# A change to a kernel

A Trainium2 kernel in raw Bass. Each change is traced through the code before it is run; then its result is given, and at the end why.

## The inputs

From the reference program:

~~~python
kernel_name = 'mk_macaron_d1_jaxref_r4_7b093c'
~~~

The reference program's inputs, by name, type and shape:

~~~text
L0_attn_hidden_states: float32 [4, 2048, 256]
L0_attn_Wq: float32 [256, 256]
L0_attn_Wk: float32 [256, 256]
L0_attn_Wv: float32 [256, 256]
L0_attn_Wo: float32 [256, 256]
L0_attn_W1: float32 [256, 128]
L0_attn_b1: float32 [128]
L0_attn_W2: float32 [128, 256]
L0_attn_b2: float32 [256]
L0_ffn_router_w: float32 [16, 256]
L0_ffn_router_bias: float32 [16]
L0_ffn_up_proj: float32 [16, 256, 128]
L0_ffn_gate_proj: float32 [16, 256, 128]
L0_ffn_down_proj: float32 [16, 128, 256]
L0_ffn_sh_gate: float32 [256, 256]
L0_ffn_sh_up: float32 [256, 256]
L0_ffn_sh_down: float32 [256, 256]
~~~

## The kernel

This version passes the check below. Parts that the changes do not touch are left out, as marked.

~~~python
from contextlib import ExitStack
import concourse.bass as bass
from concourse import mybir
F32 = mybir.dt.float32
F32R = mybir.dt.float32r
BF16 = mybir.dt.bfloat16
I32 = mybir.dt.int32
U32 = mybir.dt.uint32
U16 = mybir.dt.uint16
ALU = mybir.AluOpType
ACT = mybir.ActivationFunctionType
AX = mybir.AxisListType
ds = bass.ds
P = 128
B, S, D = 4, 2048, 256
# ... lines 16 to 20 left out
PB = TB // 2
PARTS = {0: ((0, 1, 2), (3,)), 1: ((0, 1), (2,), (3,))}
def part_of(layer, b):
    return next(n for n, p in enumerate(PARTS[layer]) if b in p)
# ... lines 25 to 43 left out
    def __init__(self, sem, per=1, head=4):
        self.sem, self.per, self.head = sem, per, head
# ... lines 46 to 49 left out
def steps(eng, n, todo, spans=None, end=None, head=None, between=None, tail=None):
    last = max(lag for lag, _ in todo)
    head = head or (last + NS - 1) // NS * NS
# ... lines 53 to 75 left out
    for i in range(first, n + last):
# ... lines 77 to 79 left out
def macaron_kernel(nc, x_in, wq, wk, wv, wo, w1, b1, w2, b2, rw_t, rbias, up, gate, down,
                   shg_t, shu_t, shd_t, out, plan):
    ctx = ExitStack()
    with ctx:
        def sb(name, shape, dt=F32):
            return ctx.enter_context(nc.sbuf_tensor(name, shape, dt))
        def signal(name, per=1, head=4):
            return Signal(ctx.enter_context(nc.semaphore(name)), per, head)
# ... lines 88 to 132 left out
        gath = sb("gathered_results", [P, 2, 2, 2, D])
        last_gath = [xn[:, 2:4], sb("gathered_last_results", [P, 2, 2, D])]
# ... lines 135 to 169 left out
        cm = sb("compressed_transposed", [P, KC, 2, CK])
        rw = cm[:, :, 0, 0:NE]
        mx = sb("score_maxima", [P, 2, P])
        mt = sb("score_maxima_transposed", [P, 2 * P], F32R)
        bst = sb("bn_stats", [P, PB, 2, 6])
        lnd = sb("mean_difference", [P, PB, 2])
        lnm = sb("mean", [P, PB, 2])
        lnv = sb("variance", [P, PB, 2])
        lnw = sb("variance_of_halves", [P, PB, 2])
        rstd = sb("rstd", [P, PB, 2])
        lnb = sb("minus_mean_by_deviation", [P, PB, 2])
        rsq = sb("rsqrt_steps", [P, PB, 2])
        logits = sb("logits", [P, NS, 2, NE])
        cmask = flat(logits[:])[:, 0:P]
        top = sb("top_values", [P, TB, 8])
        topi = sb("top_indices", [P, TB, 8], U32)
        topf = sb("top_indices_float", [P, 2, TB])
        pair_work = xa_four.rearrange("p a b c -> p (a b c)")
        expert_work = pair_work[:, 2 * NE * TB:5 * NE * TB]
        onehot = pair_work[:, 0:2 * NE * TB].rearrange("p (k e t) -> p k e t", k=2, e=NE)
        rank, tot, incl = (expert_work[:, n * NE * TB:(n + 1) * NE * TB].rearrange("p (e t) -> p e t", e=NE) for n in range(3))
        place_one = [(k_h, k_l)[n // 4].rearrange("p a b -> p (a b)")[:, (n % 4) * P:(n % 4 + 1) * P] for n in range(BUILT)]
        page_one = [q_h.rearrange("p a b c -> p (a b c)")[:, n * P:(n + 1) * P] for n in range(BUILT)]
        pagef = sb("page_of_choice", [P, 2, TB])
        placef = sb("place_in_page_of_choice", [P, 2, TB])
        listed_f = sb("rows_of_slots_float", [P, 2 * max(LARGEST)])
        listed = sb("rows_of_slots", [P, 2 * EA], U32)
        listed_w = sb("rows_of_slots_work", [P, 2 * max(LARGEST)])
        owner = sb("expert_of_page", [P, 1])
        passed = sb("experts_before_page", [P, 1])
        beyond = sb("page_beyond_expert", [P, NE])
        picked = sb("picked", [P, NE, TB], BF16)
        fresh = sb("fresh_slots_of_expert", [P, NE])
        fresh_in = sb("fresh_slots_up_to_expert", [P, NE])
        step_up = sb("fresh_page_minus_open_page", [P, NE])
        filled = sb("minus_free_slots_of_expert", [P, NE])
        open_end = sb("end_of_open_page", [P, NE])
        taken = sb("slots_taken", [P, 1])
        slotf = sb("slot_float", [P, 2, TB])
        slot = sb("slot", [P, B, 2, TB], U32)
        wexp = sb("weight_exp", [P, 3, TB])
        wts = sb("weights", [P, B, 2, TB])
        inv = sb("inverted_sums", [P, 2 * 2 * P // 32, 2])
        table = sb("experts_of_four_pairs", [1, EA // 4], I32)
        bank = [ctx.enter_context(nc.psum_tensor(f"bank{i}", [P, 512], F32)) for i in range(8)]
        weights_in = signal("weights_in", 16, 0)
        raw_in = [signal(f"raw_in{i}", 16, 0) for i in range(4)]
        raw_split = signal("raw_split", 2, 4)
        router_split = signal("router_split", 2, 0)
        consts = signal("constants_ready", 1, 0)
        gp_step = signal("gpsimd_constant_steps", 1, 0)
        phase_done = {e: signal(f"phase_done_{e}", 1, 0) for e in ("pe", "act", "dve")}
        rows_in = [signal(f"rows_in{i}", 16, 0) for i in range(NS)]
        token_in = [signal(f"token_rows_in{i}", 16, 0) for i in range(PB)]
        token_stored = [signal(f"token_sums_stored{i}", 16, 0) for i in range(PB)]
        outs_stored = [signal(f"results_stored{i}", 16, 0) for i in range(NS)]
        ln_stats = signal("ln_stats", 2)
        ln_small = signal("ln_small_steps", LN_STEPS)
        ln_rows = signal("ln_rows_normalised", 2)
        tr_pe = signal("rows_transposed")
        tr_high = signal("transposed_high_split")
        tr_low = signal("transposed_low_split")
        logits_pe = signal("logits_multiplied")
        logits_dve = signal("logits_evacuated")
        chosen = signal("logits_chosen_steps", 5)
        gu_pe = signal("shared_gate_up_multiplied", 2)
        gu_tanh = signal("shared_tanh", 2)
        gu_hid = signal("shared_hidden", 2)
        dn_pe = signal("shared_down_multiplied")
        t_out = signal("token_sums_ready")
        route = signal("route_steps", 1, 0)
        route_pe = signal("ranks_counted", 1, 0)
        words_pe = signal("page_experts_packed", 1, 0)
        route_act = signal("route_exp", 1, 0)
        routed = signal("slots_ready", 1, 0)
        table_ready = signal("expert_table_ready", 1, 0)
        placed = signal("places_ready", 1, 0)
        built = signal("place_and_page_built", 2, 0)
        inverted = signal("slots_inverted", 1, BUILT)
        list_step = signal("rows_of_slots_steps", 3, 0)
        list_ready = signal("rows_of_slots_ready", 1, 0)
        norm_stored = [signal(f"normalised_rows_stored{i}", 16, 0) for i in range(NS)]
        slots_in = [signal(f"slot_rows_in{i}", 32, 0) for i in range(NS)]
        gathered = [signal(f"gathered{i}", 64, 0) for i in range(2)]
        last_in = [signal(f"last_results_in{i}", 64, 0) for i in range(2)]
        last_out = signal("last_rows", 4)
        finals_in = [signal(f"final_results_gathered{i}", 64, 0) for i in range(PB)]
        e_tr = signal("slot_rows_transposed")
        e_high = signal("slot_high_split")
        e_low = signal("slot_low_split")
        e_gu = signal("expert_gate_up_multiplied")
        e_tanh = signal("expert_tanh")
        e_hid = signal("expert_hidden", 1)
        e_htr = signal("expert_hidden_transposed")
        e_ht = signal("expert_hidden_evacuated")
        e_dn = signal("expert_down_multiplied")
        e_out = signal("expert_rows_ready")
        sums_in = [signal(f"partial_sums_in{i}", 16, 0) for i in range(2)]
        sums_stored = [signal(f"layer_stored{i}", 16, 0) for i in range(2)]
        c_out = signal("combined_rows", 4)
        a_tr = signal("attention_rows_transposed")
        a_high = signal("attention_high_split")
        a_low = signal("attention_low_split")
        a_q = signal("queries_multiplied")
        a_qh = signal("queries_high_split", 2)
        a_ql = signal("queries_low_split", 2)
        a_mtr = signal("maxima_transposed")
        a_mt = signal("maxima_evacuated")
        a_den = signal("sums_inverted", 3)
        a_norm = signal("heads_normalised")
        a_wo = signal("output_multiplied")
        a_out = signal("attention_sums_ready")
        x_sm = signal("cross_scores", 4)
        x_mx = signal("cross_maxima", 4)
        x_st = signal("cross_scores_transposed", 4)
        x_exp = signal("cross_exp", 4)
        x_pv = signal("cross_values_steps", 4)
        s_xf = signal("context_evacuated")
        s_kv = signal("context_keys_values_multiplied", 2)
        s_kh = signal("context_keys_high")
        s_kl = signal("context_keys_low")
        s_va = signal("context_values_evacuated")
        s_h = signal("compress_hidden_multiplied")
        s_hc = signal("compress_relu")
        s_hm = signal("compress_summed")
        s_cp = signal("compress_multiplied")
        s_cm = signal("compressed_evacuated")
        s_ckv = signal("compressed_keys_values_multiplied", 2)
        s_ckh = signal("compressed_keys_high")
        s_ckl = signal("compressed_keys_low")
        s_vc = signal("compressed_values_evacuated")
        s_sm = signal("self_scores", 12)
        s_mx = signal("self_maxima", 12)
        s_st = signal("self_scores_transposed", H)
        s_exp = signal("self_exp", H)
        s_pv = signal("self_values_steps", H)
        attn_in = signal("attention_weights_in", 16, 0)
        parity_step = signal("head_parity_steps", 2, 0)
        count = {"T": 0, "E": 0, "C": 0, "R": 0, "A": 0}
        all_pairs = 0
        phases = []
        groups = combined = tables = starts = 0
        stored_of = {}
        for n, (kind, layer, b, last) in enumerate(plan):
            ph = {"kind": kind, "layer": layer, "b": b, "n": n, "ring": all_pairs}
            ph["ln"] = count["T"] + count["A"]
            ph["e_before"] = count["E"]
            ph["tokens_before"] = count["R"]
            ph["combined"] = combined
            if kind == "E":
                ph.update(e=count["E"], r=n, parts=[])
                for part in b:
                    batches = PARTS[layer][part]
                    first = sum(part_pairs(p) for p in PARTS[layer][:part])
                    ph["parts"].append({"n": part, "batches": batches, "pairs": part_pairs(batches), "first": first,
                                        "table": sum(len(PARTS[q]) for q in range(layer)) + part + 1,
                                        "lists": sum(len(PARTS[q]) for q in range(layer)) + part + 1})
                    all_pairs += part_pairs(batches)
                    count["E"] += part_pairs(batches)
                    for q in batches:
                        stored_of[layer, q] = all_pairs
                ph["pairs"] = sum(p["pairs"] for p in ph["parts"])
                ph["first"] = ph["parts"][0]["first"]
            else:
                part = part_of(layer, b)
                ph.update(par=b % 2, r=count["R"], start=PARTS[layer][part][0] == b, end=PARTS[layer][part][-1] == b,
                          first=sum(part_pairs(p) for p in PARTS[layer][:part]), table=tables, part=part)
            if kind == "T":
# ... lines 338 to 343 left out
            elif kind == "A":
                ph.update(a=count["A"], c=count["C"])
                count["C"] += PB
                count["A"] += PB
# ... lines 348 to 351 left out
            ph["last"] = []
            for q in last:
                ph["last"].append({"b": q, "l": combined})
# ... lines 355 to 357 left out
            ph["joined"] = bool(kind == "T" and n and phases[-1]["kind"] == "A" and not phases[-1]["last"])
            groups += {"T": 3 if ph["chained"] or ph["joined"] else 2, "A": PB // 2 + 1}.get(kind, 0)
            phases.append(ph)
        for ph in phases:
            after = phases[ph["n"] + 1] if ph["n"] + 1 < len(phases) else {"kind": ""}
            ph["opens"] = after if after["kind"] == "A" or after["kind"] == "T" and after["joined"] else None
            ph["next"] = phases[ph["n"] + 1] if ph["kind"] == "T" and phases[ph["n"] + 1]["kind"] == "T" else None
            ph["hosts"] = None
            if ph["kind"] == "T" and ph["b"]:
                ph["hosts"] = next(q for q in phases if q["kind"] == "T" and (q["layer"], q["b"]) == (ph["layer"], ph["b"] - 1))
            if ph["kind"] == "E" and any(B - 1 in p["batches"] for p in ph["parts"]):
                ph["hosts"] = next(q for q in phases if q["kind"] == "T" and (q["layer"], q["b"]) == (ph["layer"], B - 1))
        def inverse_width(ph):
            return 2 * part_pairs(range(PARTS[ph["layer"]][ph["part"]].index(ph["b"]) + 1))
# ... lines 372 to 375 left out
        LN_GROUPS = {"T": ((0, 2), (2, PB)), "A": ((0, 1), (1, 2)) + tuple((i, i + 2) for i in range(2, PB, 2))}
# ... lines 377 to 386 left out
        def _(sp):
# ... lines 388 to 405 left out
            def load_sum(ph, n):
                last, l = ph["last"][n // PB], ph["last"][0]["l"] + n
# ... lines 408 to 411 left out
                sp.dma_start(last_x[:, n % 2], acc_v[last["b"] * PB + n % PB]).then_inc(sums_in[n % 2].sem, 16)
            def store_sum(ph, n):
                last, l = ph["last"][n // PB], ph["last"][0]["l"] + n
                sp.wait_ge(last_out.sem, last_out.done(l))
                sp.dma_start(out_v[last["b"] * PB + n % PB], last_x[:, n % 2]).then_inc(sums_stored[n % 2].sem, 16)
# ... lines 417 to 421 left out
            def load_tokens(ph, pairs):
                src, first = acc_v if ph["layer"] else x_v, ph["b"] * PB
# ... lines 424 to 463 left out
            for ph in phases:
                if ph["kind"] == "A":
                    for sig in token_stored:
                        sp.wait_ge(sig.sem, 16 * ph["tokens_before"])
# ... lines 468 to 482 left out
                for sig in token_stored:
                    sp.wait_ge(sig.sem, 16 * ph["tokens_before"])
                if ph["kind"] == "T":
                    tokens(ph)
                elif ph["kind"] == "A":
                    for i in range(NS, PB):
                        load_rows(ph, i, i % NS)
                    if ph["last"]:
                        load_sum(ph, 0)
                        load_sum(ph, 1)
                    for i in range(PB - 1):
# ... lines 494 to 497 left out
                        if ph["last"]:
# ... lines 499 to 505 left out
                    if ph["last"]:
                        for n in (2 * PB - 2, 2 * PB - 1):
                            store_sum(ph, n)
                elif ph["kind"] == "E" and ph["last"]:
                    load_sum(ph, 0)
                    load_sum(ph, 1)
                    for n in range(PB):
                        store_sum(ph, n)
                        if n + 2 < PB:
                            load_sum(ph, n + 2)
                elif ph["kind"] == "C":
                    for i in range(PB):
                        sp.dma_start(ring[:, i], acc_v[ph["b"] * PB + i]).then_inc(token_in[i].sem, 16)
                    for i in range(PB):
                        sp.wait_ge(c_out.sem, c_out.done(ph["c"] + i))
                        sp.dma_start(out_v[ph["b"] * PB + i], ring[:, i]).then_inc(token_stored[i].sem, 16)
            for s in range(NS):
                sp.wait_ge(outs_stored[s].sem, all_pairs * (16 // NS))
            for sig in token_stored:
                sp.wait_ge(sig.sem, 16 * (count["R"] + 1))
        @block.gpsimd
        def _(gp):
            def made(ins):
                ins.then_inc(gp_step.sem, 1)
                made.n += 1
                gp.wait_ge(gp_step.sem, made.n)
            made.n = 0
            gp.sem_inc(raw_split.sem, raw_split.head * raw_split.per)
            made(gp.memset(ident[:], 0.0))
            made(gp.affine_select(out=ident[:], in_=ident[:], compare_op=ALU.not_equal, fill=1.0, base=0,
                                  pattern=[[-1, P]], channel_multiplier=1))
            gp.memset(ones_b[:], 1.0).then_inc(consts.sem, 1)
            made(gp.memset(ones_f[:], 1.0))
            made(gp.memset(below[:], 1.0))
            made(gp.affine_select(out=below[:], in_=below[:], compare_op=ALU.is_gt, fill=0.0, base=0,
                                  pattern=[[1, P]], channel_multiplier=-1))
            made(gp.memset(restart[:], 1.0))
            made(gp.memset(restart[:, :, 0:1], 0.0))
            made(gp.iota(iota_i, pattern=[[1, P]], base=0, channel_multiplier=0))
            made(gp.tensor_copy(iota_f[:], iota_i))
            made(gp.iota(page_i, pattern=[[0, 1]], base=0, channel_multiplier=P))
            made(gp.tensor_copy(page_start[:], page_i))
            made(gp.iota(token_i, pattern=[[P, TB]], base=1, channel_multiplier=1))
            made(gp.tensor_copy(token_f[:], token_i))
            made(gp.memset(digits[:], 0.0))
            for k in range(4):
                made(gp.affine_select(out=digits[:], in_=digits[:], compare_op=ALU.not_equal, fill=float(NE ** k), base=-k,
                                      pattern=[[-4, 32]], channel_multiplier=1))
            made(gp.tensor_copy(ident_b[:], ident[:]))
            made(gp.memset(mask_q[:], MASKED))
            made(gp.affine_select(out=mask_q[:], in_=mask_q[:], compare_op=ALU.is_gt, fill=0.0, base=0,
                                  pattern=[[1, P]], channel_multiplier=-1))
            made(gp.memset(mask_k[:], MASKED))
            made(gp.affine_select(out=mask_k[:], in_=mask_k[:], compare_op=ALU.is_gt, fill=0.0, base=0,
                                  pattern=[[-1, P]], channel_multiplier=1))
            for g in range(4):
                r = slice(32 * g, 32 * g + 32)
                made(gp.tensor_scalar(minus[r].rearrange("p (h k) -> p h k", h=4),
                                      ident[r, 32 * g:32 * g + 4].unsqueeze(2).broadcast_to([32, 4, CK]),
                                      -1.0, None, ALU.mult))
            made(gp.memset(mx[:], 0.0))
            made(gp.memset(va[:], 0.0))
            made(gp.memset(vc[:], 0.0))
            made(gp.memset(sumk[:], 0.0))
            made(gp.memset(sumk[:, 0, 0:HD], 1.0))
            made(gp.memset(sumk[:, 1, HD:2 * HD], 1.0))
            made(gp.memset(sumc[:], 0.0))
            made(gp.memset(sumc[0:CK, 0, :], 1.0))
            made(gp.memset(sumc[CK:P, 1, :], 1.0))
            made(gp.memset(cmask, 1.0))
            made(gp.memset(cmask.rearrange("p (g m r) -> p g m r", m=2, r=HD)[:, :, 1, :], 0.0))
            made(gp.tensor_tensor(cmask, cmask, ident[:], ALU.mult))
            gp.wait_ge(weights_in.sem, 16 * 3)
            gp.tensor_copy(rw_h, rw).then_inc(router_split.sem, 1)
            gp.wait_ge(router_split.sem, 1)
            gp.tensor_tensor(rw_l, rw, rw_h.bitcast(F32), ALU.subtract).then_inc(router_split.sem, 1)
            loads = [1, 1] + [2] * NE + [1]
            for k in range(NE + 3):
                e = k - 2
                gp.wait_ge(raw_in[k % 4].sem, 16 * sum(loads[k % 4:k + 1:4]))
                hi, lo = (sg_h[:, k], sg_l[:, k]) if k < 2 else (eg_h[:, e], eg_l[:, e]) if e < NE else (wq_h[:], wq_l[:])
                gp.tensor_copy(hi, raw[:, k % 4]).then_inc(raw_split.sem, 1)
                gp.wait_ge(raw_split.sem, raw_split.done(k, 1))
                gp.tensor_tensor(lo, raw[:, k % 4], hi.bitcast(F32), ALU.subtract).then_inc(raw_split.sem, 1)
            def results_stored(layer, b):
                for s in range(NS):
                    gp.wait_ge(outs_stored[s].sem, stored_of[layer, b] * (16 // NS))
            def gather_pair(into, sig, layer, b, i):
                part = part_of(layer, b)
                for t in range(2):
                    for k in range(2):
                        gp.indirect_dma_start(
                            into[:, t, k, :], None, ys[part],
                            bass.IndirectOffsetOnAxis(ap=slot[:, b, k, 2 * i + t:2 * i + t + 1], axis=0))\
                            .then_inc(sig.sem, 16)
            def last_pair(ph, n):
                last, l = ph["last"][n // PB], ph["last"][0]["l"] + n
                if n % PB == 0:
                    results_stored(1, last["b"])
                if n == 0:
                    gp.wait_ge(phase_done["pe"].sem, ph["n"])
                    for s in range(NS):
                        gp.wait_ge(norm_stored[s].sem, 32 * ph["tokens_before"])
# ... lines 609 to 620 stand in the diff
                if ph["last"] and b == PB:
                    for n in range(PB, PB * len(ph["last"])):
                        last_pair(ph, n)
            def gather_all(ph):
                results_stored(1, ph["b"])
                gp.wait_ge(phase_done["pe"].sem, ph["n"])
                for i in range(PB):
                    for t in range(2):
                        for k in range(2):
                            gp.indirect_dma_start(
                                final_rows[:, i, t, k, :], None, ys[ph["part"]],
                                bass.IndirectOffsetOnAxis(ap=slot[:, ph["b"], k, 2 * i + t:2 * i + t + 1], axis=0))\
                                .then_inc(finals_in[i].sem, 16)
            def slot_rows(ph):
                for s in range(NS):
                    gp.wait_ge(token_stored[s].sem, 16 * ph["tokens_before"])
                    gp.wait_ge(norm_stored[s].sem, 32 * ph["tokens_before"])
                first = 0
                begin = ph["pairs"] - 2 * PB + NS
                for part in ph["parts"]:
                    gp.wait_ge(list_ready.sem, part["lists"])
                    for i in range(first, first + part["pairs"]):
                        gp.wait_ge(e_tr.sem, e_tr.freed(ph["e"] + i, NS))
                        for t in range(2):
                            page = 2 * (ph["first"] + i) + t
                            gp.indirect_dma_start(rows[:, i % NS, t, :], None, norm_d,
                                                  bass.IndirectOffsetOnAxis(ap=listed[:, page:page + 1], axis=0))\
                                .then_inc(slots_in[i % NS].sem, 16)
                        if ph["last"] and i >= begin and i % 2 == 0:
                            last_pair(ph, (i - begin) // 2)
                    first += part["pairs"]
                if ph["last"]:
                    for n in range((ph["pairs"] - begin) // 2, PB):
                        last_pair(ph, n)
            def build(ph, n):
                g, t, k = ph["r"] * INVERSE + n, n // 2, n % 2
                width = inverse_width(ph)
                gp.wait_ge(inverted.sem, inverted.freed(g, BUILT))
                gp.tensor_scalar(place_one[n % BUILT], iota_f[:], placef[:, k, t:t + 1], None, ALU.is_equal)\
                    .then_inc(built.sem, 1)
                gp.tensor_scalar(page_one[n % BUILT][:, 0:width], iota_f[:, 0:width], pagef[:, k, t:t + 1],
                                 token_f[:, t:t + 1], ALU.is_equal, ALU.mult).then_inc(built.sem, 1)
            for ph in phases:
                if ph["opens"] and ph["kind"] != "A":
                    if ph["kind"] == "E":
                        slot_rows(ph)
                    gather(ph["opens"], 0, 2)
                if ph["kind"] == "T" and ph["hosts"]:
                    gp.wait_ge(placed.sem, ph["hosts"]["r"] + 1)
                    for n in range(INVERSE):
                        build(ph["hosts"], n)
                elif ph["kind"] == "E" and not ph["opens"]:
                    slot_rows(ph)
                elif ph["kind"] == "A":
                    gather(ph, 2, PB)
                elif ph["kind"] == "C":
                    gather_all(ph)
            for sig in sums_stored:
                gp.wait_ge(sig.sem, 8 * combined)
        @block.scalar
        def _(act):
            for sig in (ln_rows, tr_high, gu_tanh, e_high, e_tanh, e_out, a_high, a_qh, a_mt, x_exp, s_xf, s_kh, s_va,
                        s_hc, s_cm, s_ckh, s_vc, s_exp):
                act.sem_inc(sig.sem, sig.head * sig.per)
            def apply_norm(ph, i, src, dst):
                act.wait_ge(ln_small.sem, ln_small.done(ln_group(ph, i)))
                for t in range(2):
                    act.activation(dst[:, t, :], src[:, t, :], ACT.Identity, bias=lnb[:, i, t:t + 1],
                                   scale=rstd[:, i, t:t + 1]).then_inc(ln_rows.sem, 1)
            def token_apply(ph, i):
                act.wait_ge(norm_stored[i % NS].sem, 16 * (2 * ph["r"] + i // NS))
                apply_norm(ph, i, ring[:, i], xn[:, i % NS])
            def token_high(ph, i):
                g, k = ph["t"] + i, i % 2
                act.wait_ge(tr_pe.sem, tr_pe.done(g))
                act.wait_ge(gu_pe.sem, gu_pe.freed(g, 2))
                act.activation(flat(xt_h[:, k]), bank[k][:], ACT.Copy)\
                    .then_inc(tr_high.sem, 1)
            def attention_apply(ph, i):
                if i > 1:
                    act.wait_ge(a_tr.sem, a_tr.done(ph["a"] + i - 2))
                apply_norm(ph, i, xa(i), xln[:, i % 2])
            def tokens(ph):
# ... lines 704 to 709 left out
                for sig in sums_stored:
                    act.wait_ge(sig.sem, 8 * ph["combined"])
# ... lines 712 to 731 left out
            def experts(ph):
# ... lines 733 to 753 left out
                into, before = [None], 0
                def store(i, s):
                    part, start = into[0]
# ... lines 757 to 759 left out
                def part_begins(part, start):
                    def enter():
                        into[0] = part, start
# ... lines 763 to 862 left out
            for ph in phases:
                if not ph["chained"]:
                    fence(act, "act", ph["n"])
                {"T": tokens, "E": experts, "C": lambda ph: None, "A": attention}[ph["kind"]](ph)
# ... lines 867 to 869 left out
        def _(dve):
            for sig in (ln_stats, ln_small, tr_low, logits_dve, chosen, last_out, gu_hid, t_out, e_low, e_hid, e_ht, c_out, a_low,
                        a_ql, a_den, a_norm, a_out, x_mx, s_kl, s_hm, s_ckl, s_mx):
                dve.sem_inc(sig.sem, sig.head * sig.per)
# ... lines 874 to 1108 left out
                a = step(dve.tensor_tensor(owner[:], owner[:], passed[:], ALU.add))
                assert a == ROUTE_OWNED + ROUTE_RESET * ph["start"]
                a = step(dve.tensor_tensor(beyond[:], fresh_in[:], open_end[:], ALU.subtract))
                after(a)
                a = step(dve.scalar_tensor_tensor(beyond[:], fresh[:], 0.0, beyond[:], ALU.is_gt, ALU.mult))
                after(a)
                step(dve.tensor_tensor(open_end[:], open_end[:], beyond[:], ALU.add))
                dve.wait_ge(route_act.sem, ph["r"] + 1)
                a = step(dve.tensor_scalar(wexp[:, 2, :], wexp[:, 1, :], 1.0, None, ALU.add))
                after(a)
                a = step(dve.reciprocal(wexp[:, 2, :], wexp[:, 2, :]))
                after(a)
                step(dve.tensor_scalar(wts[:, ph["b"], 0, :], wexp[:, 2, :], 0.5, None, ALU.mult))
                a = step(dve.scalar_tensor_tensor(wts[:, ph["b"], 1, :], wexp[:, 1, :], 0.5, wexp[:, 2, :],
                                                  ALU.mult, ALU.mult))
                assert n[0] == ROUTE + ROUTE_RESET * ph["start"]
                yield
            def build(ph, n):
                g, t, k = ph["r"] * INVERSE + n, n // 2, n % 2
                width = inverse_width(ph)
                dve.wait_ge(placed.sem, ph["r"] + 1)
                dve.wait_ge(inverted.sem, inverted.freed(g, BUILT))
                dve.tensor_scalar(place_one[n % BUILT], iota_f[:], placef[:, k, t:t + 1], None, ALU.is_equal)                    .then_inc(built.sem, 1)
                dve.tensor_scalar(page_one[n % BUILT][:, 0:width], iota_f[:, 0:width], pagef[:, k, t:t + 1],
                                  token_f[:, t:t + 1], ALU.is_equal, ALU.mult).then_inc(built.sem, 1)
            def list_slots(ph):
                r, width = ph["r"], inverse_width(ph)
                found = bank[5][:, NE * TB:NE * TB + width]
                dve.wait_ge(inverted.sem, inverted.done(r * INVERSE + INVERSE - 1))
                if ph["end"]:
                    dve.wait_ge(words_pe.sem, ph["table"] + 1)
                dve.tensor_scalar(listed_w[:, 0:width], found, 0.0, float(ph["b"] * S - 1), ALU.is_gt, ALU.mult)                    .then_inc(list_step.sem, 1)
                dve.tensor_tensor(listed_f[:, 0:width], found, listed_f[:, 0:width], ALU.add).then_inc(list_step.sem, 1)
                dve.wait_ge(list_step.sem, list_step.done(r, 2))
                dve.tensor_tensor(listed_f[:, 0:width], listed_f[:, 0:width], listed_w[:, 0:width], ALU.add)                    .then_inc(list_step.sem, 1)
                if ph["end"]:
                    pairs, first = part_pairs(PARTS[ph["layer"]][ph["part"]]), ph["first"]
                    dve.wait_ge(list_step.sem, list_step.done(r, 3))
                    dve.tensor_copy(listed[:, 2 * first:2 * (first + pairs)], listed_f[:, 0:2 * pairs])                        .then_inc(list_ready.sem, 1)
                    dve.tensor_copy(table[:, first // 4:(first + pairs) // 4].bitcast(U16),
                                    bank[5][0:1, WORDS:WORDS + pairs // 2]).then_inc(table_ready.sem, 1)
            def experts(ph):
                def low(i, s):
                    g, k = ph["e"] + i, s % 2
                    dve.wait_ge(e_high.sem, e_high.done(g))
                    dve.tensor_tensor(flat(xt_l[:, k]), bank[k][:], flat(xt_h[:, k]).bitcast(F32), ALU.subtract)\
                        .then_inc(e_low.sem, 1)
                def hidden(i, s):
                    g, k = ph["e"] + i, s % 2
                    gu = bank[2 + k][:].rearrange("p (t m n) -> p t m n", t=2, m=2)
                    t_ = th[:, k].rearrange("p (t n) -> p t n", t=2)
                    dve.wait_ge(e_tanh.sem, e_tanh.done(g))
                    dve.wait_ge(e_htr.sem, e_htr.freed(g, 2))
                    dve.tensor_tensor(hid[:, k].rearrange("p (t n) -> p t n", t=2), t_, gu[:, :, 1, :], ALU.mult)\
                        .then_inc(e_hid.sem, 1)
                def turned(i, s):
                    g, k = ph["e"] + i, s % 2
                    dve.wait_ge(e_htr.sem, e_htr.done(g))
                    dve.wait_ge(e_dn.sem, e_dn.freed(g, 2))
                    dve.tensor_copy(ht[:, k], bank[4][:, 0:2 * P]).then_inc(e_ht.sem, 1)
                def sum_two(j):
                    for s in range(2):
                        last_sum(ph, 2 * j + s, s)
                host, between = ph["hosts"], None
                hosted = route_slots(host, bank[5]) if host else None
                def between(i):
                    if i < ROUTE_CHUNKS:
                        next(hosted)
                    for n in range(3 * (i - ROUTE_CHUNKS), 3 * (i - ROUTE_CHUNKS) + 3):
                        if 0 <= n < INVERSE:
                            build(host, n)
                    if i == LISTED_AT:
                        list_slots(host)
                begun = HOSTED if host else NS
                summed = PB // 2 if ph["last"] else 0
                def tail(i):
                    if ph["opens"] and -2 <= i <= 0:
                        attention_head(ph["opens"], i + 2)
                bodies = (ph["pairs"] - begun) // NS - summed - (ph["opens"] is not None)
                spans = [(bodies, None, None), (summed, sum_two, None)]
                steps(dve, ph["pairs"], [(0, low), (1, hidden), (2, turned)], spans=spans, head=begun,
                      between=between if host else None, tail=tail)
            def combine_pair(b, i, s, g, src, dst):
                dve.wait_ge(gathered[s % 2].sem, (g - s % 2) * 32 + 64)
                add_results(gath[:, s % 2], c_out, b, i, g, src, dst)
            def add_results(results, sig, b, i, g, src, dst):
                for t in range(2):
                    dve.scalar_tensor_tensor(src(t), results[:, t, 0, :],
                                             wts[:, b, 0, ds(2 * i + t, 1)], src(t),
                                             ALU.mult, ALU.add).then_inc(sig.sem, 1)
                for t in range(2):
                    dve.wait_ge(sig.sem, sig.done(g, 1 + t))
                    dve.scalar_tensor_tensor(dst(t), results[:, t, 1, :],
                                             wts[:, b, 1, ds(2 * i + t, 1)], src(t),
                                             ALU.mult, ALU.add).then_inc(sig.sem, 1)
            def last_sum(ph, n, s):
                l, b = ph["last"][0]["l"] + n, ph["last"][n // PB if isinstance(n, int) else 0]["b"]
                dve.wait_ge(sums_in[s].sem, (l - s) * 8 + 16)
                dve.wait_ge(last_in[s].sem, (l - s) * 32 + 64)
                add_results(last_gath[s], last_out, b, n % PB if isinstance(n, int) else n, l,
                            lambda t: last_x[:, s, t, :], lambda t: last_x[:, s, t, :])
            def combine(ph):
                for i in range(PB):
                    dve.wait_ge(token_in[i].sem, 16 * (count["R"] + 1))
                    dve.wait_ge(finals_in[i].sem, 64)
                    add_results(final_rows[:, i], c_out, ph["b"], i, ph["c"] + i, lambda t: ring[:, i, t, :],
                                lambda t: ring[:, i, t, :])
            def attention(ph):
                def ready(i):
                    rows_ready(ph, i)
                def low(i):
                    a = ph["a"] + i
                    dve.wait_ge(a_high.sem, a_high.done(a))
                    if i == 0:
                        dve.wait_ge(s_xf.sem, s_xf.done(a // PB))
                    dve.tensor_tensor(flat(xt_l[:, 0]), bank[0][:], flat(xt_h[:, 0]).bitcast(F32), ALU.subtract)\
                        .then_inc(a_low.sem, 1)
                def queries_low(i):
                    a = ph["a"] + i
                    dve.wait_ge(a_qh.sem, a_qh.done(a))
                    dve.tensor_tensor(flat(q_l[:, i % 2]), bank[1][:], flat(q_h[:, i % 2]).bitcast(F32), ALU.subtract)\
                        .then_inc(a_ql.sem, 2)
                def maxima(i):
                    a = ph["a"] + i
                    x = a - a // PB - 1
                    dve.wait_ge(a_mtr.sem, a_mtr.freed(a, 1))
                    for n in range(4):
                        dve.wait_ge(x_sm.sem, x_sm.done(x, n + 1))
                        dve.tensor_reduce(mx[:, :, 32 * n:32 * n + 4],
                                          bank[2 + n][:].rearrange("p (t h k) -> p t h k", t=2, h=4),
                                          AX.X, ALU.max).then_inc(x_mx.sem, 1)
                def norm(i):
                    a = ph["a"] + i
                    if i == 0:
                        dve.wait_ge(s_pv.sem, s_pv.done(a // PB))
                    else:
                        dve.wait_ge(x_pv.sem, x_pv.done(a - a // PB - 1))
                        dve.wait_ge(a_wo.sem, a_wo.freed(a, 1))
                    dve.transpose(flat(xt_f), bank[7][:]).then_inc(a_den.sem, 1)
                    dve.wait_ge(a_den.sem, a_den.done(a, 1))
                    dve.reciprocal(inv[:], flat(xt_f).rearrange("p (b m r) -> p b m r", m=2, r=HD)[:, :, :, 0])\
                        .then_inc(a_den.sem, 1)
                    dve.wait_ge(a_den.sem, a_den.done(a, 2))
                    dve.transpose(flat(xt_f).rearrange("p (b m r) -> p b m r", m=2, r=HD),
                                  inv[:].unsqueeze(3).broadcast_to([P, 2 * 2 * P // 32, 2, HD])).then_inc(a_den.sem, 1)
                    dve.wait_ge(a_den.sem, a_den.done(a))
                    dve.tensor_tensor(flat(xt_f), bank[6][:], flat(xt_f), ALU.mult).then_inc(a_norm.sem, 1)
                def add(i):
                    a, s = ph["a"] + i, i % NS
                    dve.wait_ge(a_wo.sem, a_wo.done(a))
                    dve.wait_ge(outs_stored[s].sem, used(ph, i, s) - 16)
                    dve.tensor_tensor(flat(outs[:, s]), output_bank(ph, i)[:], flat(xa(i)[:]), ALU.add)\
                        .then_inc(a_out.sem, 1)
                def context(b):
                    dve.wait_ge(s_kh.sem, s_kh.done(b))
                    dve.tensor_tensor(flat(k_l[:]), bank[2][:], flat(k_h[:]).bitcast(F32), ALU.subtract)\
                        .then_inc(s_kl.sem, 1)
                    dve.wait_ge(s_hc.sem, s_hc.done(b))
                    dve.tensor_reduce(hm[:], hc[:].rearrange("p (n r) -> p n r", r=CTX // CK), AX.X, ALU.add)\
                        .then_inc(s_hm.sem, 1)
                    dve.wait_ge(a_qh.sem, a_qh.done(ph["a"]))
                    for m in range(2):
                        dve.scalar_tensor_tensor(flat(q_l[:, m]), bank[1][:], parity[:, m:m + 1],
                                                 flat(q_h[:, m]).bitcast(F32), ALU.mult, ALU.subtract)\
                            .then_inc(a_ql.sem, 1)
                    dve.wait_ge(a_mtr.sem, a_mtr.freed(ph["a"], 1))
                    for n in range(12):
                        if n == 4:
                            layer_norm(ph, 1)
                        if n == 8:
                            dve.wait_ge(s_ckh.sem, s_ckh.done(b))
                            keys = bank[7][:, 6 * CK:8 * CK].rearrange("p (k n) -> p k n", k=KC)
                            for m in range(2):
                                ins = dve.scalar_tensor_tensor(kc_l[:, :, m * CK:(m + 1) * CK], keys, parity[:, m:m + 1],
                                                               kc_h[:, :, m * CK:(m + 1) * CK].bitcast(F32),
                                                               ALU.mult, ALU.subtract)
                            ins.then_inc(s_ckl.sem, 1)
                        t, w = (0, 4) if n < 4 else (1, 2)
                        h0 = 32 * (n % 4) + 2 * (n // 8)
                        dve.wait_ge(s_sm.sem, s_sm.done(b, n + 1))
                        dve.tensor_reduce(mx[:, t, h0:h0 + w], bank[2 + n % 4][:].rearrange("p (h k) -> p h k", h=w),
                                          AX.X, ALU.max).then_inc(s_mx.sem, 1)
# ... lines 1291 to 1299 left out
                for i in range(1, PB):
# ... lines 1301 to 1318 left out
                    if ph["last"]:
# ... lines 1320 to 1324 left out
                if ph["last"]:
# ... lines 1326 to 1331 left out
            for ph in phases:
                if not ph["chained"]:
                    fence(dve, "dve", ph["n"])
                {"T": tokens, "E": experts, "C": combine, "A": attention}[ph["kind"]](ph)
# ... lines 1336 to 1338 left out
        def _(pe):
            for sig in (inverted, tr_pe, logits_pe, gu_pe, dn_pe, e_tr, e_gu, e_htr, e_dn, a_tr, a_q, a_mtr,
                        a_wo, x_sm, x_st, x_pv, s_kv, s_h, s_cp, s_ckv, s_sm, s_st, s_pv):
                pe.sem_inc(sig.sem, sig.head * sig.per)
# ... lines 1343 to 1351 left out
            def three(out_, lh, ll, rh, rl, first, last):
                pe.matmul(out_, lh, rh, start=first, stop=False)
                pe.matmul(out_, lh, rl, start=False, stop=False)
                return pe.matmul(out_, ll, rh, start=False, stop=last)
            def ranks(ph, into):
                pe.wait_ge(route.sem, ph["route"] + ROUTE_PICKED)
                pe.matmul(into[:, 0:NE * TB], below[:], flat(picked[:]), start=True, stop=True)
                pe.matmul(into[:, NE * TB:2 * NE * TB], ones_b[:], flat(picked[:]), start=True, stop=True)\
# ... lines 1360 to 1436 left out
            def experts(ph):
                pe.wait_ge(table_ready.sem, ph["parts"][0]["table"])
                if ph["layer"] == 0:
# ... lines 1440 to 1606 left out
            def minus_max(g, out_, heads, cols, last):
# ... lines 1608 to 1610 left out
                return pe.matmul(out_, w, mt[group[g], cols], start=False, stop=last)
# ... lines 1612 to 1717 left out
            for ph in phases:
                if not ph["chained"]:
                    fence(pe, "pe", ph["n"])
                {"T": tokens, "E": experts, "C": lambda ph: None, "A": attention}[ph["kind"]](ph)
# ... lines 1722 to 1743 left out
def make_plan():
    plan = [("T", 0, b, ()) for b in range(B)] + [("E", 0, (0, 1), ())]
    for b in range(B - 1):
        plan += [("A", 0, b, ()), ("T", 1, b, ())]
    return plan + [("E", 1, (0,), ()), ("A", 0, B - 1, (0, 1)), ("T", 1, B - 1, ()), ("E", 1, (1, 2), (2,)),
# ... lines 1749 to 1768 left out
~~~

## The check

Each version is built for the chip and then run in the instruction-level simulator with its race detector on. The run must end, and the outputs must be finite and agree with the reference within bounds. A version can fail by a data race, a semaphore race, a deadlock, NaN or inf, wrong values, a read of memory that it has not written, or a refusal by the build. The simulator fills memory that was never written with NaN and refuses most reads of bytes that still belong to an earlier tile.

## Change 1, to the kernel above

~~~diff
--- before.py
+++ after.py
@@ -609,12 +609,15 @@
                 if n >= 2:
                     gp.wait_ge(last_out.sem, last_out.done(l - 2))
                 gather_pair(last_gath[n % 2], last_in[n % 2], 1, last["b"], n % PB)
+                if ph["kind"] == "A":
+                    gp.wait_ge(last_in[n % 2].sem, (l - n % 2) * 32 + 48)
             def gather(ph, a, b):
                 results_stored(0, ph["b"])
                 for i in range(a, b):
                     c = ph["c"] + i
                     gp.wait_ge(c_out.sem, c_out.freed(c, 2))
                     gather_pair(gath[:, c % 2], gathered[c % 2], 0, ph["b"], i)
+                    gp.wait_ge(gathered[c % 2].sem, (c - c % 2) * 32 + 48)
                     if ph["last"] and i >= 4:
                         for n in range(2 * i - 8, 2 * i - 6):
                             last_pair(ph, n)
~~~

### Trace

1. Hunk by hunk. In `last_pair`, after `gather_pair(last_gath[n % 2], last_in[n % 2], ...)`, gpsimd in an "A" phase gains a wait on `last_in[n % 2]` for `(l - n % 2) * 32 + 48`. In `gather`, after each `gather_pair(gath[:, c % 2], gathered[c % 2], ...)`, gpsimd gains a wait on `gathered[c % 2]` for `(c - c % 2) * 32 + 48`. No buffer, PSUM bank, shape, index or increment changes.

2. Increments per pair. `gather_pair` loops `for t in range(2)` and `for k in range(2)`, so it issues four indirect DMAs, each with `.then_inc(sig.sem, 16)`, to one semaphore. One pair adds 64. The vector engine waits in `combine_pair` for `(g - s % 2) * 32 + 64` and in `last_sum` for `(l - s) * 32 + 64`, both the full total.

3. By hand for `gathered`, with PB = 8 (S / 128 = 16, halved). Phase A of b = 0 has c = 0..7. c = 0: base 0, total 64, new wait 48. c = 1: other semaphore, 48. c = 2: base 64, total 128, wait 112. c = 7: base 192, total 256, wait 240. Each new wait stands 16 below the total.

4. Can the wait hang? The four DMAs are issued by gpsimd just before it, and nothing else is needed for them to land: their offsets in `slot` and their source `ys` sit behind `results_stored`. The value 48 is always reached. The first use, `gather(ph["opens"], 0, 2)`, waits only on its own DMAs, so it holds gpsimd briefly and closes no cycle. No deadlock.

5. Can an older use of the same slot mix in? For c = 2, `gp.wait_ge(c_out.sem, c_out.freed(c, 2))` needs the combine of c = 0, and that waited for 64 on `gathered[0]`. So at issue the semaphore holds exactly the base, and the four DMAs of this pair are the only ones outstanding. Mixing across pairs closes there.

6. Mixing inside the pair: which increments meet 48? All four DMAs are in flight with no wait between them. The Trainium skill's DMA page says completion is not FIFO per issuing engine, that two DMAs through one engine are not ordered, and that with DMAs sharing a semaphore an intermediate value does not say which bytes have landed; only the full count does. The three completions that give 48 may therefore be (t,k) = 00, 01, 10, or any other three, or on the chip a mixture of sixteenths from all four. Different sets of increments meet the same wait, and the fourth increment is unordered with it. That is a semaphore race at the very first trip, c = 0.

7. Does any data depend on this wait? The next gpsimd work is the next pair, into the other slot with its own semaphore, or `last_pair`. The readers `add_results` still stand behind the 64 waits. So no stale read of `gath` or `last_gath` follows, and values would be right. The damage is only the ambiguous wait.

8. `last_pair`, in the A phase of b = 3 with last = (0, 1): `combined` starts at 0, so l = n = 0..15. Inside `gather`, i = 4 gives n = 0, 1 and i = 7 gives n = 6, 7; after it n = 8..15. n = 0: wait 48 of 64. n = 2: `last_out.done(l - 2)` first, then base 64 and wait 112 of 128. n = 15: base 448, wait 496 of 512. The form is the same: three of four unordered completions. In E phases the guard `ph["kind"] == "A"` skips it.

9. Do other printed waits on DMA counts stand below an outstanding total? `outs_stored` is waited by the vector engine for `used(ph, i, s) - 16` before the slot is rewritten, which appears to chain the stores of a slot one by one (`used` and the store lines are left out). `raw_in[k % 4]` is waited for the sum of that slot's loads. `finals_in[i]` is waited for 64 of 64. `weights_in` is waited for 16 * 3, but its loads are left out. The printed gathers use full totals, so the new waits differ in kind.

10. Weighing. Deadlock, values and memory reads are sound. What remains is a wait for 48 on a semaphore that four mutually unordered DMAs raise to 64, first met at c = 0 when the first attention phase is opened. It is there on every schedule, provided the detector treats DMAs of one queue as unordered, as the skill does. If it took them as ordered, the version would pass. The forecast is a semaphore race.

Verdict before the run: it fails with a semaphore race (chance of passing: 22 in 100).

### Result

The version failed with a semaphore race.

~~~text
SemaphoreRace: Pool (I-2006) waits for semaphore $169 gathered0 >= 48, which can be met by Pool (I-1995) (incremented it to 16), Pool (I-1998) (incremented it to 32), Pool (I-2001) (incremented it to 48) and also by Pool (I-1998) (incremented it to 32), Pool (I-2001) (incremented it to 48), Pool (I-2004) (incremented it to 64): on hardware the wait may pass after either.
~~~

## Trying a fix

Step 6 found this fault. The message's `gathered0 >= 48` is the new wait at c = 0; the DMAs I-1995, I-1998, I-2001 and I-2004 are its unordered four. Only base + 64 names one set. Step 8's `last_in` wait has the same slip and needs the same total.

~~~diff
--- before.py
+++ after.py
@@ -611,5 +611,5 @@
                 gather_pair(last_gath[n % 2], last_in[n % 2], 1, last["b"], n % PB)
                 if ph["kind"] == "A":
-                    gp.wait_ge(last_in[n % 2].sem, (l - n % 2) * 32 + 48)
+                    gp.wait_ge(last_in[n % 2].sem, (l - n % 2) * 32 + 64)
             def gather(ph, a, b):
                 results_stored(0, ph["b"])
@@ -618,5 +618,5 @@
                     gp.wait_ge(c_out.sem, c_out.freed(c, 2))
                     gather_pair(gath[:, c % 2], gathered[c % 2], 0, ph["b"], i)
-                    gp.wait_ge(gathered[c % 2].sem, (c - c % 2) * 32 + 48)
+                    gp.wait_ge(gathered[c % 2].sem, (c - c % 2) * 32 + 64)
                     if ph["last"] and i >= 4:
                         for n in range(2 * i - 8, 2 * i - 6):
~~~

At base + 64 all four completions are counted, and the next pair on that semaphore is issued by gpsimd after the wait, so no other set can meet it. The vector engine already waits for the same totals. The new risk is gpsimd blocking longer, but only on its own issued DMAs, so no cycle of waits closes. Buffers and increments stay as they were. A pass is very likely. Chance of passing: 96 in 100.

The patched version passed the check.

The run confirms that full totals remove the semaphore race; the patched version was not run on a chip. The patch cures the fault and keeps both pacing waits. It gives up the overlap that the change left: gpsimd now holds until all four gathers have landed, not until 48 of their 64 increments have arrived. The `last_in` wait was changed in the same run, so its part is not proven alone. The printed lines show no further place to mend.

## Why change 1 failed

What decides the case is that the increments which the wait does not count are ordered neither after the wait nor after those that it counts. With all four DMAs in flight and unordered, only the full total leaves none uncounted. The rule is borne out by the message and agrees with the DMA page of the Trainium skill: completion is not FIFO per issuing engine, and only the full count says that the data has landed. Before the change, the printed waits on these semaphores were the vector engine's full totals in `combine_pair` and `last_sum`.

By the code only the checker objects. On a chip the wait could pass after any mixture, but it only paces gpsimd, and the readers of the failing version still waited for `(g - s % 2) * 32 + 64` and `(l - s) * 32 + 64`. Not run on a chip.

The trace in hindsight. The forecast was right, and step 6 decided it. Recounted, 48, 112 and 240 for c = 0, 2, 7 hold, and so do 48, 112 and 496 for n = 0, 2, 15. One sentence of step 7 is too narrow: after `gather(ph["opens"], 0, 2)` in a "T" phase that has `ph["hosts"]`, the next gpsimd work is `build`, not another pair or `last_pair`, and the same holds after the last wait of an "A" phase whose following "T" phase has `ph["hosts"]` and opens nothing; `build` does not touch `gath` or `last_gath`, so the step's conclusion holds. The result settles the doubt in step 10, whether the detector orders the completions of DMAs of one queue: for this wait, on the one semaphore that the four raise, it does not. Step 8's sibling wait on `last_in` has the same fault by the code, though the run stopped before naming it; in the patched version it waits for the full total. Step 3's PB = 8 rests on a left-out line for TB, step 5 on the unseen body of `freed`, and step 9 on the unseen `used` and stores.

To carry over. When a wait is added on a semaphore that several unordered DMAs raise, check that every increment it does not count is ordered after the wait or after the increments that it counts. Where the DMAs in flight are mutually unordered, only their full total meets this, and a wait for three of four is a semaphore race even where no data depends on it.
